# Two graph neural network layers over a dense 5120-node adjacency matrix

A Trainium2 kernel in raw Bass, and a series of changes to it. Each change is traced through the code, then its result is given.

The kernel normalizes `x`, forms `e_sb`, and accumulates a two-hop product with `adj` in the PSUM banks `H` over five superpanels of 1024 columns, each swept in ten row groups. Sync issues the loads of `turned` and `striped` and shares those of `strip_in` with scalar; tensor transposes blocks of `turned` into `TA`, scalar copies them to `turned_t`, and vector transposes `strip_in` into `strip_t`. While one superpanel is added into `H`, tensor builds the next one's column sums, weighted by `e_sb`, in `TT` through `share`. A second phase normalizes the result, streams `adj` again in units for a degree-scaled aggregation, and stores the output through gpsimd. Explicit semaphores with counts that grow per group and per superpanel order everything between engines.

## The inputs

The reference program's inputs, by name, type and shape:

~~~text
x: float32 [5120, 64]
adj: float32 [5120, 5120]
L0_gnn_W_u: float32 [64, 64]
L0_gnn_diag_u: float32 [2048]
L0_gnn_par_u: float32 [2]
L0_gnn_W_i: float32 [64, 64]
L0_gnn_diag_i: float32 [3072]
L0_gnn_par_i: float32 [2]
L0_gnn_ln_gamma: float32 [64]
L0_gnn_ln_beta: float32 [64]
L1_gnn_W: float32 [64, 128]
~~~

## The kernel

This version passes the check below.

~~~python
from contextlib import ExitStack
import concourse.bass as bass
from concourse import mybir
F32 = mybir.dt.float32
ALU = mybir.AluOpType
ACT = mybir.ActivationFunctionType
AX = mybir.AxisListType.X
P = 128
HALF = 64
BLK = 32
EPS = 1e-5
def gnn_kernel(nc, x, adj, w_u, diag_u, par_u, w_i, diag_i, par_i, gamma, beta, w_l1, out):
    N, E = x.shape
    N_USERS = diag_u.shape[0]
    assert E == HALF and w_l1.shape[0] == E
    TILES = N // P
    Q = 4
    GW = Q * P
    GROUPS = N // GW
    CW = 512
    CC = CW // P
    SW = CW // 4
    SUPER = N // (2 * CW)
    TURNS = GROUPS * CC + 1
    BANKS = GROUPS // 2
    CHUNKS = TILES // 8
    CT = 8
    QUARTER = N // 4
    UW = 256
    UNITS = QUARTER // UW
    UC = UW // BLK
    assert CC == Q and UNITS * 2 == GROUPS and CW == 2 * UW and N_USERS % (CT * P) == 0
    with ExitStack() as ctx:
        def sb(name, shape):
            return ctx.enter_context(nc.sbuf_tensor(name, shape, F32))
        def bank(name):
            return ctx.enter_context(nc.psum_tensor(name, [P, 512], F32))
        def sem(name):
            return ctx.enter_context(nc.semaphore(name))
        turned = sb("turned", [P, GROUPS, Q, CW])
        striped = sb("striped", [P, 2, Q, CW])
        unit_in = turned[:, :, :, :].rearrange("p (s a) q c -> p s (a q c)", s=UNITS).rearrange(
            "p s (b c) -> p s b c", c=UW)
        last_in = striped[:, :, :, :].rearrange("p a q c -> p (a q c)").rearrange(
            "p (b c) -> p b c", c=UW)
        unit_t = sb("unit_t", [P, 2, UC, GW])
        turned_t = unit_t[:, 0, :, :].rearrange("p (s c) r -> p s c r", s=2)
        strip_t = unit_t[:, 1, :, :].rearrange("p (s c) r -> p s c r", s=2)
        work = sb("work", [P, 3 * TILES * E])
        cen, sq, h0 = (work[:, i * TILES * E:(i + 1) * TILES * E].rearrange("p (t e) -> p t e", e=E)
                       for i in range(3))
        f_cols = h0
        strip_in = work[:, 0:2 * GW // BLK * SW].rearrange("p (s b c) -> p s b c", s=2, c=SW)
        xs = sb("xs", [P, TILES, E])
        res = sb("res", [P, TILES, E])
        e_sb = sb("e_sb", [P, TILES, E])
        f_sb = e_sb
        hT = sb("hT", [P, BANKS, GW])
        junk = hT[:, 1:5, :]
        degp = sb("degp", [P, 2 * SUPER, TILES])
        rdeg = sb("rdeg", [P, TILES])
        h0T = unit_t[:, 0, 0, :].rearrange("p (j r) -> p j r", j=Q)
        w_user = unit_t[:, 0, 1, 0:P]
        w_item = unit_t[:, 0, 1, P:2 * P]
        wl = unit_t[0:E, 0, 2, 0:2 * E]
        wl_sw = unit_t[0:E, 0, 2, 2 * E:4 * E]
        diag = unit_t[0:TILES, 0, 3, 0:P]
        tT = sb("tT", [P, CW])
        t_sb = sb("t_sb", [P, CC, 2, E])
        ident = sb("ident", [P, P])
        center = sb("center", [P, P])
        zero_w = sb("zero_w", [P, E])
        w1T = sb("w1T", [P, P])
        w2T = sb("w2T", [P, E])
        par = sb("par", [P, 4])
        parp = sb("parp", [P, 2])
        scale = sb("scale", [P, TILES])
        gam = sb("gam", [P, E])
        bet = sb("bet", [P, E])
        s1 = sb("s1", [P, TILES])
        s2 = sb("s2", [P, TILES])
        rs = sb("rs", [P, TILES])
        sn = sb("sn", [P, TILES])
        after = 0
        def place(n):
            nonlocal after
            after += n
            assert after <= 2 * TILES * E
            return work[:, after - n:after]
        stage = place(2 * Q * E).rearrange("p (u q e) -> p u q e", u=2, q=Q)
        fT = place(2 * 2 * P).rearrange("p (u j r) -> p u j r", u=2, j=2)
        nT = place(2 * GW).rearrange("p (u r) -> p u r", u=2)
        o1 = place(Q * E).rearrange("p (q e) -> p q e", q=Q)
        o2 = place(Q * E).rearrange("p (q e) -> p q e", q=Q)
        obuf = place(2 * Q * E).rearrange("p (u q e) -> p u q e", u=2, q=Q)
        H = [bank(f"H{b}") for b in range(BANKS)]
        TT = bank("TT")
        TA = [bank("TA0"), bank("TA1")]
        x_full = [sem(f"x_full{c}") for c in range(CHUNKS)]
        const_full = sem("const_full")
        turned_full = [sem(f"turned_full{R}") for R in range(GROUPS)]
        striped_full = [sem(f"striped_full{k}") for k in range(2)]
        strip_full = [sem(f"strip_full{k}") for k in range(2)]
        last_full = sem("last_full")
        unit_full = [sem(f"unit_full{s}") for s in range(UNITS)]
        ident_step = sem("ident_step")
        zeros_ready = sem("zeros_ready")
        zeros_used = sem("zeros_used")
        consts_ready = sem("consts_ready")
        dve_chain = sem("dve_chain")
        pool_chain = sem("pool_chain")
        const_t = sem("const_t")
        cen_ready = sem("cen_ready")
        sq_ready = sem("sq_ready")
        var_ready = sem("var_ready")
        std_ready = sem("std_ready")
        h0_ready = sem("h0_ready")
        h0T_psum = sem("h0T_psum")
        h0T_ready = sem("h0T_ready")
        hw_psum = sem("hw_psum")
        e_ready = sem("e_ready")
        res_ready = sem("res_ready")
        blocks_t = sem("blocks_t")
        t_psum = sem("t_psum")
        turn_full = sem("turn_full")
        turned_used = sem("turned_used")
        strip_t_full = sem("strip_t_full")
        strip_used = sem("strip_used")
        shared = sem("shared")
        tT_ready = sem("tT_ready")
        deg_turned = sem("deg_turned")
        deg_striped = sem("deg_striped")
        sum_ready = sem("sum_ready")
        hT_ready = sem("hT_ready")
        hc_psum = sem("hc_psum")
        hsq_ready = sem("hsq_ready")
        hstd_ready = sem("hstd_ready")
        hvar_ready = sem("hvar_ready")
        c1_ready = sem("c1_ready")
        c1sq_ready = sem("c1sq_ready")
        c1var_ready = sem("c1var_ready")
        c1std_ready = sem("c1std_ready")
        f_ready = sem("f_ready")
        fcols_dve = sem("fcols_dve")
        fcols_act = sem("fcols_act")
        unit_t_full = sem("unit_t_full")
        unit_used = sem("unit_used")
        nT_ready = sem("nT_ready")
        stage_ready = sem("stage_ready")
        fT_psum = sem("fT_psum")
        fT_ready = sem("fT_ready")
        out_psum = sem("out_psum")
        o1_ready = sem("o1_ready")
        o2_ready = sem("o2_ready")
        obuf_ready = sem("obuf_ready")
        stored = [sem("stored0"), sem("stored1")]
        x_v = x.rearrange("(c p) e -> p c e", p=P)
        a_panel = adj.rearrange("(r q p) c -> r p q c", q=Q, p=P)
        a_strip = adj.rearrange("(b k) c -> k b c", k=BLK)
        out_v = out.rearrange("(c p) e -> p c e", p=P)
        def both(ap, n):
            return ap.unsqueeze(2).to_broadcast([P, n, E])
        def rows(ap, n):
            return ap.unsqueeze(1).to_broadcast([P, n, E])
        def tiles(k):
            return slice(CT * k, CT * k + CT)
        def strips(eng, g, dst, col, quarter, blocks):
            w = dst.shape[2]
            cols = slice(col + g * quarter, col + g * quarter + w) if isinstance(col, int) \
                else bass.ds(col + g * quarter, w)
            return eng.dma_start(dst[BLK * g:BLK * g + BLK, :, :], a_strip[:, blocks, cols])
        def group_blocks(R):
            n = GW // BLK
            return slice(n * R, n * R + n) if isinstance(R, int) else bass.ds(R * n, n)
        def turn(R, c):
            return R * CC + c + (1 if R or c >= 2 else 0)
        block = ctx.enter_context(nc.Block())
        @block.sync
        def _(sp):
            for k in range(CHUNKS):
                sp.dma_start(xs[:, tiles(k), :], x_v[:, tiles(k), :]).then_inc(x_full[k], 16)
            def load_turned(R, col):
                sp.dma_start(turned[:, R, :, :], a_panel[R][:, :, col]).then_inc(turned_full[R], 16)
            def load_striped(R, col):
                sp.dma_start(striped[:, R % 2, :, :], a_panel[R][:, :, col]).then_inc(striped_full[R % 2], 16)
            order = [2, 3, 5, 6, 7, 8, 9, 10, 10, 10]
            for R in range(GROUPS):
                for r in range(order[R - 1] if R else 0, order[R]):
                    if r < GROUPS:
                        load_turned(r, slice(0, CW))
                if R >= 2:
                    sp.wait_ge(shared, Q * (R - 1))
                    sp.wait_ge(deg_striped, Q * (R - 1))
                load_striped(R, slice(CW, 2 * CW))
                if R == 6:
                    sp.wait_ge(h0_ready, CHUNKS)
                    for g in range(2):
                        strips(sp, g, strip_in[:, 0, :, :], CW, SW, group_blocks(0)).then_inc(strip_full[0], 16)
            with sp.Fori(0, SUPER - 1) as i:
                for R in range(GROUPS):
                    before = sp.snap(i * TILES + Q * (GROUPS + R - 1))
                    col = sp.snap(i * (2 * CW) + 3 * CW)
                    sp.wait_ge(shared, before)
                    sp.wait_ge(deg_striped, before)
                    load_striped(R, bass.ds(col, CW))
                    read = sp.snap(i * TILES + Q * (R + 1))
                    col = sp.snap(i * (2 * CW) + 2 * CW)
                    sp.wait_ge(blocks_t, read)
                    sp.wait_ge(deg_turned, read)
                    load_turned(R, bass.ds(col, CW))
                    free = sp.snap(i * GROUPS + R)
                    cols = [sp.snap(i * (2 * CW) + ((CW if R < GROUPS - 1 else 3 * CW) + g * SW)) for g in range(2)]
                    sp.wait_ge(strip_t_full, free)
                    for g in range(2):
                        strips(sp, g, strip_in[:, (R + 1) % 2, :, :], cols[g], 0, group_blocks((R + 1) % GROUPS))\
                            .then_inc(strip_full[(R + 1) % 2], 16)
            sp.wait_ge(shared, SUPER * TILES)
            sp.wait_ge(deg_striped, SUPER * TILES)
            sp.wait_ge(deg_turned, SUPER * TILES)
            for R in range(GROUPS):
                if R < GROUPS - 1:
                    sp.wait_ge(strip_t_full, (SUPER - 1) * GROUPS + R)
                    for g in range(2):
                        strips(sp, g, strip_in[:, (R + 1) % 2, :, :], (2 * SUPER - 1) * CW, SW,
                               group_blocks(R + 1)).then_inc(strip_full[(R + 1) % 2], 16)
                if R == 0:
                    for g in range(2):
                        strips(sp, g, last_in, (UNITS - 1) * UW, QUARTER, group_blocks(GROUPS - 1))\
                            .then_inc(last_full, 16)
                if R % 2:
                    m = R // 2
                    sp.wait_ge(blocks_t, (SUPER - 1) * TILES + Q * (R + 1))
                    for g in range(2):
                        strips(sp, g, unit_in[:, m, :, :], m * UW, QUARTER, group_blocks(0))\
                            .then_inc(unit_full[m], 16)
            def load_units(R, n=UNITS):
                for v in range(n):
                    sp.wait_ge(unit_t_full, R * (2 * UNITS) + (2 * (v + 1) - 2 * UNITS))
                    for g in range(2):
                        strips(sp, g, unit_in[:, v, :, :], v * UW, QUARTER, group_blocks(R))\
                            .then_inc(unit_full[v], 16)
            with sp.Fori(1, GROUPS - 1) as R:
                load_units(R)
            load_units(GROUPS - 1, UNITS - 1)
            for s in range(2):
                sp.wait_ge(stored[s], 16 * (GROUPS // 2))
        @block.gpsimd
        def _(pool):
            pool.memset(ident[:, :], 0.0).then_inc(ident_step, 1)
            pool.memset(zero_w[:, :], 0.0).then_inc(zeros_ready, 1)
            pool.memset(hT[:, 0, :], 0.0).then_inc(zeros_ready, 1)
            pool.memset(center[:, :], 0.0).then_inc(ident_step, 1)
            pool.wait_ge(ident_step, 2)
            pool.affine_select(out=ident[:, :], in_=ident[:, :], compare_op=ALU.not_equal, fill=1.0,
                               base=0, pattern=[[-1, P]], channel_multiplier=1).then_inc(ident_step, 1)
            pool.wait_ge(const_full, 16 * 14)
            for k in range(CHUNKS):
                pool.wait_ge(h0_ready, k + 1)
                pool.tensor_tensor(res[:, tiles(k), :], xs[:, tiles(k), :], h0[:, tiles(k), :], ALU.add)\
                    .then_inc(pool_chain, 1)
                pool.wait_ge(pool_chain, k + 1)
                pool.tensor_tensor(res[:, tiles(k), :], res[:, tiles(k), :], rows(bet[:, :], CT), ALU.add)\
                    .then_inc(res_ready, 1)
            pool.wait_ge(f_ready, CHUNKS)
            for u in range(2):
                pool.tensor_copy(stage[:, u, :, :], f_sb[:, Q * u:Q * u + Q, :]).then_inc(stage_ready, 1)
            def store(R, u):
                pool.wait_ge(obuf_ready, R + 1)
                t = slice(Q * R, Q * R + Q) if isinstance(R, int) else bass.ds(R * Q, Q)
                pool.dma_start(out_v[:, t, :], obuf[:, u, :, :]).then_inc(stored[u], 16)
            with pool.Fori(0, GROUPS // 2 - 1) as it:
                for u in range(2):
                    store(it * 2 + u, u)
                    pool.wait_ge(fT_psum, it * 2 + (u + 1))
                    pool.tensor_copy(stage[:, u, :, :], f_sb[:, bass.ds(it * (2 * Q) + (2 + u) * Q, Q), :])\
                        .then_inc(stage_ready, 1)
            for u in range(2):
                store(GROUPS - 2 + u, u)
        @block.tensor
        def _(pe):
            pe.wait_ge(ident_step, 3)
            pe.wait_ge(zeros_ready, 2)
            for R in range(GROUPS):
                a = HALF * (R % 2)
                mm = pe.matmul(H[R // 2][a:a + HALF, :], zero_w[:, :], hT[:, 0, :], start=True, stop=False,
                               skip_group_check=True)
            mm.then_inc(zeros_used, 1)
            pe.wait_ge(const_full, 16 * 14)
            pe.transpose(TA[0][:, 0:TILES], diag[:, :], ident[0:TILES, 0:TILES])
            pe.transpose(TA[0][:, 64:128], wl[:, :], ident[0:E, 0:E])
            pe.transpose(TA[0][:, 128:192], wl_sw[:, :], ident[0:E, 0:E]).then_inc(const_t, 1)
            pe.wait_ge(consts_ready, 1)
            for k in range(CHUNKS):
                pe.wait_ge(h0_ready, k + 1)
                if k:
                    pe.wait_ge(h0T_ready, k)
                for j in range(Q):
                    pair = h0[:, CT * k + 2 * j:CT * k + 2 * j + 2, :].rearrange("p t e -> p (t e)")
                    mm = pe.transpose(TA[0][:, j * P:(j + 1) * P], pair, ident[:, :])
                mm.then_inc(h0T_psum, 1)
                pe.wait_ge(h0T_ready, k + 1)
                if k:
                    pe.wait_ge(e_ready, k)
                w = w_user if CT * k * P < N_USERS else w_item
                for j in range(Q):
                    mm = pe.matmul(TA[1][:, j * P:(j + 1) * P], h0T[:, j, :], w[:, :], start=True, stop=True)
                mm.then_inc(hw_psum, 1)
            def share_turned(R, q):
                return pe.matmul(TT[0:HALF, :], e_sb[:, Q * R + q, :], turned[:, R, q, :],
                                 start=(R == 0 and q == 0), stop=(R == GROUPS - 1 and q == Q - 1),
                                 skip_group_check=True)
            def share_striped(R, q):
                return pe.matmul(TT[HALF:P, :], e_sb[:, Q * R + q, :], striped[:, R % 2, q, :],
                                 start=(R == 0 and q == 0), stop=(R == GROUPS - 1 and q == Q - 1),
                                 skip_group_check=True)
            def wait_loads(i1, R):
                pe.wait_ge(turned_full[R], i1 * 16)
                pe.wait_ge(striped_full[R % 2], (i1 - 1) * (16 * UNITS) + (16 * (R // 2) + 16))
            def share(i1, R):
                wait_loads(i1, R)
                for q in range(Q):
                    share_turned(R, q)
                    mm = share_striped(R, q)
                mm.then_inc(shared, Q)
            def turn_blocks(i, R, c):
                k = turn(R, c)
                if k >= 2:
                    pe.wait_ge(turn_full, i * TURNS + (k - 1))
                elif not (isinstance(i, int) and i == 0):
                    pe.wait_ge(turn_full, i * TURNS)
                for q in range(Q):
                    mm = pe.transpose(TA[k % 2][:, q * P:(q + 1) * P],
                                      turned[:, R, q, c * P:(c + 1) * P], ident[:, :])
                mm.then_inc(blocks_t, 1)
            def add_turned(R, c):
                a = HALF * (R % 2)
                mm = pe.matmul(H[R // 2][a:a + HALF, :], t_sb[:, c, 0, :], turned_t[:, R % 2, c, :],
                               start=False, stop=False, skip_group_check=True)
                if c == CC - 1:
                    mm.then_inc(turned_used, 1)
            def add_strip(R, c, last):
                a = HALF * (R % 2)
                mm = pe.matmul(H[R // 2][a:a + HALF, :], t_sb[:, c, 1, :], strip_t[:, R % 2, c, :],
                               start=False, stop=last and c == CC - 1, skip_group_check=True)
                if c == CC - 1:
                    mm.then_inc(sum_ready if last and R == GROUPS - 1 else strip_used, 1)
            def superpanel(i, last=False):
                for R in range(GROUPS):
                    turn_blocks(i, R, 0)
                    turn_blocks(i, R, 1)
                    if R == 0:
                        pe.wait_ge(tT_ready, i * 2 + 2)
                        pe.wait_ge(turn_full, i * TURNS + 1)
                        for c in range(CC):
                            mm = pe.transpose(TA[0][:, c * P:(c + 1) * P], tT[:, c * P:(c + 1) * P],
                                              ident[:, :])
                        mm.then_inc(t_psum, 1)
                    else:
                        pe.wait_ge(turn_full, i * TURNS + (turn(R - 1, CC - 1) + 1))
                        if R > 1:
                            pe.wait_ge(strip_t_full, i * GROUPS + (R - 1))
                        for c in range(CC):
                            add_turned(R - 1, c)
                            if R > 1:
                                add_strip(R - 2, c, last)
                    turn_blocks(i, R, 2)
                    turn_blocks(i, R, 3)
                    if R and not last:
                        share(i + 2, R - 1)
                pe.wait_ge(turn_full, i * TURNS + TURNS)
                pe.wait_ge(strip_t_full, i * GROUPS + (GROUPS - 1))
                for c in range(CC):
                    add_turned(GROUPS - 1, c)
                    add_strip(GROUPS - 2, c, last)
                pe.wait_ge(strip_t_full, i * GROUPS + GROUPS)
                if last:
                    for c in range(CC):
                        add_strip(GROUPS - 1, c, last)
                else:
                    wait_loads(i + 2, GROUPS - 1)
                    for c in range(CC):
                        add_strip(GROUPS - 1, c, last)
                        share_turned(GROUPS - 1, c)
                    for q in range(Q):
                        mm = share_striped(GROUPS - 1, q)
                    mm.then_inc(shared, Q)
            for R in range(GROUPS):
                if R % 2 == 0:
                    pe.wait_ge(e_ready, R // 2 + 1)
                share(1, R)
            with pe.Fori(0, SUPER - 1) as i:
                superpanel(i)
            superpanel(SUPER - 1, last=True)
            mid = [TA[0], TA[1], TT, H[0], H[1]]
            for b in range(BANKS):
                pe.wait_ge(hT_ready, b + 1)
                for q in range(Q):
                    mm = pe.matmul(mid[b][:, q * P:(q + 1) * P], hT[:, b, q * P:(q + 1) * P],
                                   center[:, :], start=True, stop=True)
                mm.then_inc(hc_psum, 1)
            def group_out_t(R1, u):
                pe.wait_ge(stage_ready, R1)
                if not (isinstance(R1, int) and R1 == 1):
                    pe.wait_ge(fT_ready, R1 - 1)
                for j in range(2):
                    mm = pe.transpose(TA[0][:, j * P:(j + 1) * P],
                                      stage[:, u, 2 * j:2 * j + 2, :].rearrange("p t e -> p (t e)"),
                                      ident[:, :])
                mm.then_inc(fT_psum, 1)
            def group_out(R1, u):
                pe.wait_ge(fT_ready, R1)
                pe.wait_ge(nT_ready, R1)
                if not (isinstance(R1, int) and R1 == 1):
                    pe.wait_ge(o2_ready, R1 - 1)
                for j in range(2):
                    pe.matmul(TA[1][:, j * P:(j + 1) * P], fT[:, u, j, :], w1T[:, :], start=True, stop=True)
                for q in range(Q):
                    mm = pe.matmul(TA[1][:, (Q + q) * E:(Q + q + 1) * E], nT[:, u, q * P:(q + 1) * P],
                                   w2T[:, :], start=True, stop=True)
                mm.then_inc(out_psum, 1)
            def group_b(R, u, first=False):
                for v in range(UNITS):
                    m = R * UNITS + v
                    pe.wait_ge(unit_t_full, m * 2 + 2)
                    if v == 0 and not first:
                        pe.wait_ge(nT_ready, R - 1)
                    for c in range(UC):
                        a = HALF * (c % 2)
                        mm = pe.matmul(H[u][a:a + HALF, :], f_cols[:, UC * v + c, :],
                                       unit_t[:, (UNITS * u + v) % 2, c, :], start=(v == 0 and c < 2),
                                       stop=(v == UNITS - 1 and c >= UC - 2), skip_group_check=True)
                    mm.then_inc(unit_used, 1)
                    if v == 1:
                        group_out_t(R + 1, u)
                    if v == 3 and not (isinstance(R, int) and R == 0):
                        group_out(R, 1 - u)
            pe.wait_ge(fcols_dve, 1)
            pe.wait_ge(fcols_act, 1)
            group_b(0, 0, first=True)
            group_b(1, 1, first=True)
            with pe.Fori(1, GROUPS // 2) as it:
                group_b(it * 2, 0)
                group_b(it * 2 + 1, 1)
            group_out(GROUPS, 1)
        @block.scalar
        def _(act):
            small = [(diag[0:N_USERS // P, :], diag_u.rearrange("(c p) -> c p", p=P)),
                     (diag[N_USERS // P:TILES, :], diag_i.rearrange("(c p) -> c p", p=P)),
                     (par[:, 0:2], par_u.partition_broadcast(P)), (par[:, 2:4], par_i.partition_broadcast(P)),
                     (gam[:, :], gamma.partition_broadcast(P)), (bet[:, :], beta.partition_broadcast(P)),
                     (w_user[0:E, 0:E], w_u), (w_user[E:P, E:P], w_u),
                     (w_item[0:E, 0:E], w_i), (w_item[E:P, E:P], w_i),
                     (wl[:, 0:E], w_l1[:, 0:E]), (wl[:, E:], w_l1[:, E:]),
                     (wl_sw[:, 0:E], w_l1[:, E:]), (wl_sw[:, E:], w_l1[:, 0:E])]
            assert len(small) == 14
            for dst, src in small:
                act.dma_start(dst, src).then_inc(const_full, 16)
            for k in range(CHUNKS):
                act.wait_ge(cen_ready, k + 1)
                act.activation(sq[:, tiles(k), :], cen[:, tiles(k), :], ACT.Square).then_inc(sq_ready, 1)
                act.wait_ge(var_ready, k + 1)
                act.activation(s2[:, tiles(k)], s1[:, tiles(k)], ACT.Sqrt).then_inc(std_ready, 1)
                act.wait_ge(h0T_psum, k + 1)
                if k:
                    act.wait_ge(hw_psum, k)
                act.copy(h0T[:, :, :], TA[0][:, :].rearrange("p (j r) -> p j r", j=Q)).then_inc(h0T_ready, 1)
            def degrees(i2, R, q0, n, first=False):
                for q in range(q0, q0 + n):
                    if not first or R:
                        act.wait_ge(deg_striped, Q * R + q - (Q - 1) if first else i2 * (TILES // 2) + (Q * R + q - (Q - 1)))
                    place = degp[:, i2 + 1, Q * R + q:Q * R + q + 1] if isinstance(i2, int) else \
                        degp[:, bass.ds(i2 + 1, 1), Q * R + q:Q * R + q + 1].rearrange("p a b -> p (a b)")
                    act.activation(junk[:, q, :], striped[:, R % 2, q, :], ACT.Copy, accum_out=place)                        .then_inc(deg_striped, 1)
            def to_sbuf(i, R, c):
                k = turn(R, c)
                act.wait_ge(blocks_t, i * TILES + (CC * R + c + 1))
                if c == 0:
                    if R >= 2:
                        act.wait_ge(turned_used, i * GROUPS + (R - 1))
                    elif not (isinstance(i, int) and i == 0):
                        act.wait_ge(turned_used, i * GROUPS)
                act.copy(turned_t[:, R % 2, c, :], TA[k % 2][:, :]).then_inc(turn_full, 1)
            def superpanel(i, last=False):
                act.wait_ge(shared, i * TILES + TILES)
                act.copy(tT[0:HALF, :], TT[0:HALF, :]).then_inc(tT_ready, 1)
                act.copy(tT[HALF:P, :].rearrange("p (c g k) -> p g c k", g=4, c=CC),
                         TT[HALF:P, :].rearrange("p (g c k) -> p g c k", g=4, c=CC)).then_inc(tT_ready, 1)
                for R in range(GROUPS):
                    to_sbuf(i, R, 0)
                    to_sbuf(i, R, 1)
                    if R == 0:
                        act.wait_ge(t_psum, i + 1)
                        act.copy(t_sb[:, :, :, :], TA[0][:, :].rearrange("p (c w e) -> p c w e", c=CC, w=2))\
                            .then_inc(turn_full, 1)
                    elif not last:
                        act.wait_ge(striped_full[(R - 1) % 2], i * (16 * UNITS) + (16 * UNITS + 16 * ((R - 1) // 2) + 16))
                        degrees(i * 2 + 2, R - 1, 0, 2)
                    to_sbuf(i, R, 2)
                    to_sbuf(i, R, 3)
                    if R and not last:
                        degrees(i * 2 + 2, R - 1, 2, 2)
                    if not (last and R == GROUPS - 1):
                        act.wait_ge(strip_t_full, i * GROUPS + R)
                        for g in range(2, 4):
                            strips(act, g, strip_in[:, (R + 1) % 2, :, :],
                                   i * (2 * CW) + (CW if R < GROUPS - 1 else 3 * CW), SW,
                                   group_blocks((R + 1) % GROUPS)).then_inc(strip_full[(R + 1) % 2], 16)
                    if last and R == 0:
                        act.wait_ge(shared, SUPER * TILES)
                        act.wait_ge(deg_striped, SUPER * TILES)
                        for g in range(2, 4):
                            strips(act, g, last_in, (UNITS - 1) * UW, QUARTER, group_blocks(GROUPS - 1))\
                                .then_inc(last_full, 16)
                    if last and R % 2:
                        act.wait_ge(blocks_t, i * TILES + CC * (R + 1))
                        act.wait_ge(deg_turned, SUPER * TILES)
                        for g in range(2, 4):
                            strips(act, g, unit_in[:, R // 2, :, :], R // 2 * UW, QUARTER, group_blocks(0))\
                                .then_inc(unit_full[R // 2], 16)
                if not last:
                    act.wait_ge(striped_full[(GROUPS - 1) % 2], i * (16 * UNITS) + 2 * 16 * UNITS)
                    degrees(i * 2 + 2, GROUPS - 1, 0, Q)
            act.wait_ge(zeros_used, 1)
            for R in range(GROUPS):
                act.wait_ge(striped_full[R % 2], 16 * (R // 2) + 16)
                degrees(0, R, 0, Q, first=True)
                if R == 6:
                    act.wait_ge(h0_ready, CHUNKS)
                    for g in range(2, 4):
                        strips(act, g, strip_in[:, 0, :, :], CW, SW, group_blocks(0)).then_inc(strip_full[0], 16)
            with act.Fori(0, SUPER - 1) as i:
                superpanel(i)
            superpanel(SUPER - 1, last=True)
            act.wait_ge(sum_ready, 1)
            for b in range(BANKS):
                act.copy(hT[:, b, :], H[b][:, :]).then_inc(hT_ready, 1)
            mid = [TA[0], TA[1], TT, H[0], H[1]]
            for b in range(BANKS):
                act.wait_ge(hc_psum, b + 1)
                act.activation(sq[:, tiles(b), :].rearrange("p (h q) e -> p q h e", h=2),
                               mid[b][:, :].rearrange("p (q h e) -> p q h e", q=Q, h=2),
                               ACT.Square).then_inc(hsq_ready, 1)
            act.wait_ge(hvar_ready, 1)
            act.activation(s2[:, :], s1[:, :], ACT.Sqrt).then_inc(hstd_ready, 1)
            for b in range(BANKS):
                act.wait_ge(c1_ready, b + 1)
                act.activation(sq[:, tiles(b), :], cen[:, tiles(b), :], ACT.Square).then_inc(c1sq_ready, 1)
            act.wait_ge(c1var_ready, 1)
            act.activation(s2[:, :], s1[:, :], ACT.Sqrt).then_inc(c1std_ready, 1)
            act.wait_ge(f_ready, CHUNKS)
            for g in range(1):
                for q in range(4):
                    cp = act.copy(f_cols[BLK * g:BLK * g + BLK, :, :].rearrange("p (a q) e -> p a q e", q=4)[:, :, q, :],
                                  f_sb[BLK * q:BLK * q + BLK, 10 * g:10 * g + 10, :])
            cp.then_inc(fcols_act, 1)
            def group_b(R, u, loads=UNITS, first=False):
                for v in range(UNITS):
                    if v < loads:
                        act.wait_ge(unit_t_full, R * (2 * UNITS) + 2 * (v + 1))
                        for g in range(2, 4):
                            strips(act, g, unit_in[:, v, :, :], v * UW, QUARTER, group_blocks(R + 1))\
                                .then_inc(unit_full[v], 16)
                    if v == 2:
                        act.wait_ge(fT_psum, R + 1)
                        if not first:
                            act.wait_ge(out_psum, R - 1)
                        act.copy(fT[:, u, :, :], TA[0][:, 0:2 * P].rearrange("p (j r) -> p j r", j=2))\
                            .then_inc(fT_ready, 1)
                act.wait_ge(unit_used, R * UNITS + UNITS)
                act.copy(nT[:, u, :], H[u][:, :]).then_inc(nT_ready, 1)
            group_b(0, 0, first=True)
            group_b(1, 1, first=True)
            with act.Fori(1, GROUPS // 2 - 1) as it:
                group_b(it * 2, 0)
                group_b(it * 2 + 1, 1)
            group_b(GROUPS - 2, 0, loads=UNITS - 1)
            group_b(GROUPS - 1, 1, loads=0)
        @block.vector
        def _(dve):
            chain = [0]
            def link(ins):
                chain[0] += 1
                ins.then_inc(dve_chain, 1)
                dve.wait_ge(dve_chain, chain[0])
            def inverse(t):
                link(dve.reciprocal(rs[:, t], s2[:, t]))
                link(dve.tensor_tensor(sn[:, t], rs[:, t], rs[:, t], ALU.mult))
                link(dve.tensor_tensor(sn[:, t], sn[:, t], s1[:, t], ALU.mult))
                link(dve.tensor_scalar(sn[:, t], sn[:, t], -0.5, 1.5, ALU.mult, ALU.add))
                link(dve.tensor_tensor(rs[:, t], rs[:, t], sn[:, t], ALU.mult))
            dve.wait_ge(ident_step, 3)
            for a in (0, HALF):
                link(dve.memset(center[a:a + HALF, a:a + HALF], -1.0 / E))
            for w in (w_user, w_item, w1T):
                dve.memset(w[0:E, E:P], 0.0)
                link(dve.memset(w[E:P, 0:E], 0.0))
            link(dve.tensor_tensor(center[:, :], center[:, :], ident[:, :], ALU.add))
            def constants():
                dve.wait_ge(const_t, 1)
                dve.wait_ge(const_full, 16 * 14)
                link(dve.tensor_copy(w1T[0:E, 0:E], TA[0][0:E, 64:128]))
                link(dve.tensor_copy(w1T[E:P, E:P], TA[0][E:P, 128:192]))
                link(dve.tensor_copy(w2T[0:E, :], TA[0][0:E, 128:192]))
                link(dve.tensor_copy(w2T[E:P, :], TA[0][E:P, 64:128]))
                link(dve.tensor_tensor(parp[:, :], par[:, 0:4:2], par[:, 1:4:2], ALU.mult))
                NU = N_USERS // P
                link(dve.tensor_scalar(scale[:, 0:NU], TA[0][:, 0:NU], parp[:, 0:1], None, ALU.mult))
                dve.tensor_scalar(scale[:, NU:TILES], TA[0][:, NU:TILES], parp[:, 1:2], None, ALU.mult)\
                    .then_inc(consts_ready, 1)
            def normalize(k):
                t = tiles(k)
                dve.wait_ge(x_full[k], 16)
                link(dve.tensor_reduce(s1[:, t], xs[:, t, :], AX, ALU.add))
                link(dve.tensor_scalar(s1[:, t], s1[:, t], 1.0 / E, None, ALU.mult))
                dve.tensor_tensor(cen[:, t, :], xs[:, t, :], both(s1[:, t], CT), ALU.subtract)\
                    .then_inc(cen_ready, 1)
                dve.wait_ge(sq_ready, k + 1)
                link(dve.tensor_reduce(s1[:, t], sq[:, t, :], AX, ALU.add))
                dve.tensor_scalar(s1[:, t], s1[:, t], 1.0 / E, EPS, ALU.mult, ALU.add).then_inc(var_ready, 1)
                dve.wait_ge(std_ready, k + 1)
                inverse(t)
                dve.scalar_tensor_tensor(h0[:, t, :], cen[:, t, :], 0.0, both(rs[:, t], CT), ALU.max,
                                         ALU.mult).then_inc(h0_ready, 1)
            def embed(k):
                t = tiles(k)
                dve.wait_ge(hw_psum, k + 1)
                link(dve.tensor_tensor(e_sb[:, t, :], TA[1][:, :].rearrange("p (t e) -> p t e", t=CT),
                                       both(scale[:, t], CT), ALU.mult))
                dve.tensor_tensor(e_sb[:, t, :], e_sb[:, t, :], h0[:, t, :], ALU.add).then_inc(e_ready, 1)
            for k in range(CHUNKS):
                normalize(k)
                if k == 0:
                    constants()
                else:
                    embed(k - 1)
            embed(CHUNKS - 1)
            def degrees(i2, i1, R):
                dve.wait_ge(turned_full[R], i1 * 16)
                place = degp[:, i2, Q * R:Q * R + Q] if isinstance(i2, int) else \
                    degp[:, bass.ds(i2, 1), Q * R:Q * R + Q].rearrange("p j q -> p (j q)")
                dve.tensor_reduce(place, turned[:, R, :, :], AX, ALU.add).then_inc(deg_turned, Q)
            def superpanel(i, last=False):
                for R in range(GROUPS):
                    dve.wait_ge(strip_full[R % 2], i * (64 * UNITS) + (64 * (R // 2) + 64))
                    if R >= 2:
                        dve.wait_ge(strip_used, i * GROUPS + (R - 1))
                    elif not (isinstance(i, int) and i == 0):
                        dve.wait_ge(strip_used, i * GROUPS)
                    dve.transpose(strip_t[:, R % 2, :, :].rearrange("p c (b k) -> p b c k", k=BLK),
                                  strip_in[:, R % 2, :, :].rearrange("p b (c k) -> p b c k", k=BLK))\
                        .then_inc(strip_t_full, 1)
                    if R and not last:
                        degrees(i * 2 + 2, i + 2, R - 1)
                if not last:
                    degrees(i * 2 + 2, i + 2, GROUPS - 1)
            for R in range(GROUPS):
                degrees(0, 1, R)
            with dve.Fori(0, SUPER - 1) as i:
                superpanel(i)
            superpanel(SUPER - 1, last=True)
            def transpose_unit(src, k):
                for half in range(2):
                    b = slice(half * (GW // BLK // 2), (half + 1) * (GW // BLK // 2))
                    r = slice(half * (GW // 2), (half + 1) * (GW // 2))
                    dve.transpose(unit_t[:, k, :, r].rearrange("p c (b k) -> p b c k", k=BLK),
                                  src[:, b, :].rearrange("p b (c k) -> p b c k", k=BLK))\
                        .then_inc(unit_t_full, 1)
            dve.wait_ge(deg_turned, SUPER * TILES)
            dve.wait_ge(deg_striped, SUPER * TILES)
            link(dve.tensor_reduce(rdeg[:, :], degp[:, :, :].rearrange("p j c -> p c j"), AX, ALU.add))
            link(dve.tensor_scalar(rdeg[:, :], rdeg[:, :], 1.0, None, ALU.add))
            link(dve.reciprocal(rdeg[:, :], rdeg[:, :]))
            dve.wait_ge(sum_ready, 1)
            for m in range(2):
                dve.wait_ge(unit_full[m], 64)
                transpose_unit(unit_in[:, m, :, :], m)
            mid = [TA[0], TA[1], TT, H[0], H[1]]
            for b in range(BANKS):
                dve.wait_ge(hsq_ready, b + 1)
                link(dve.tensor_reduce(s1[:, tiles(b)], sq[:, tiles(b), :], AX, ALU.add))
            dve.tensor_scalar(s1[:, :], s1[:, :], 1.0 / E, EPS, ALU.mult, ALU.add).then_inc(hvar_ready, 1)
            dve.wait_ge(hstd_ready, 1)
            inverse(slice(0, TILES))
            dve.wait_ge(res_ready, CHUNKS)
            for b in range(BANKS):
                t = tiles(b)
                for h in range(2):
                    th = slice(CT * b + Q * h, CT * b + Q * h + Q)
                    link(dve.tensor_tensor(cen[:, th, :], mid[b][:, :].rearrange("p (q h e) -> p h q e", q=Q, h=2)[:, h],
                                           both(rs[:, th], Q), ALU.mult))
                link(dve.tensor_tensor(cen[:, t, :], cen[:, t, :], rows(gam[:, :], CT), ALU.mult))
                link(dve.tensor_tensor(xs[:, t, :], cen[:, t, :], res[:, t, :], ALU.add))
                link(dve.tensor_reduce(s1[:, t], xs[:, t, :], AX, ALU.add))
            link(dve.tensor_scalar(s1[:, :], s1[:, :], 1.0 / E, None, ALU.mult))
            for b in range(BANKS):
                t = tiles(b)
                dve.tensor_tensor(cen[:, t, :], xs[:, t, :], both(s1[:, t], CT), ALU.subtract).then_inc(c1_ready, 1)
            for b in range(BANKS):
                t = tiles(b)
                dve.wait_ge(c1sq_ready, b + 1)
                link(dve.tensor_reduce(s1[:, t], sq[:, t, :], AX, ALU.add))
            dve.tensor_scalar(s1[:, :], s1[:, :], 1.0 / E, EPS, ALU.mult, ALU.add).then_inc(c1var_ready, 1)
            dve.wait_ge(c1std_ready, 1)
            inverse(slice(0, TILES))
            for b in range(BANKS):
                t = tiles(b)
                dve.scalar_tensor_tensor(f_sb[:, t, :], cen[:, t, :], 0.0, both(rs[:, t], CT), ALU.max,
                                         ALU.mult).then_inc(f_ready, 1)
            dve.wait_ge(f_ready, CHUNKS)
            for g in range(1, 4):
                for q in range(4):
                    cp = dve.tensor_copy(f_cols[BLK * g:BLK * g + BLK, :, :].rearrange("p (a q) e -> p a q e", q=4)[:, :, q, :],
                                         f_sb[BLK * q:BLK * q + BLK, 10 * g:10 * g + 10, :])
            cp.then_inc(fcols_dve, 1)
            def group_out(R1, R_half, u, first=False):
                cols = TA[1][:, :].rearrange("p (w q e) -> p w q e", q=Q, w=2)
                dve.wait_ge(out_psum, R1)
                if not (isinstance(R1, int) and R1 == 1):
                    dve.wait_ge(obuf_ready, R1 - 1)
                t = slice(Q * R1 - Q, Q * R1) if isinstance(R1, int) else bass.ds(R1 * Q - Q, Q)
                dve.tensor_tensor(o1[:, :, :], cols[:, 1, :, :], both(rdeg[:, t], Q), ALU.mult)\
                    .then_inc(o1_ready, 1)
                dve.tensor_tensor(o2[:, :, :], cols[:, 0, :, :], xs[:, t, :], ALU.add).then_inc(o2_ready, 1)
                dve.wait_ge(o1_ready, R1)
                dve.wait_ge(o2_ready, R1)
                if not first:
                    dve.wait_ge(stored[u], R_half * 16)
                dve.tensor_tensor(obuf[:, u, :, :], o1[:, :, :], o2[:, :, :], ALU.add).then_inc(obuf_ready, 1)
            def units_ahead(R, u, loads, n=UNITS):
                for w in range(2, 2 + n):
                    if n < UNITS and w == UNITS - 1:
                        dve.wait_ge(last_full, 64)
                    else:
                        dve.wait_ge(unit_full[w % UNITS], loads + w // UNITS * 64)
                    dve.wait_ge(unit_used, R * UNITS + (w - 1))
                    src = last_in if n < UNITS and w == UNITS - 1 else unit_in[:, w % UNITS, :, :]
                    transpose_unit(src, (UNITS * u + w) % 2)
            units_ahead(0, 0, 64)
            units_ahead(1, 1, 128)
            group_out(1, 0, 0, first=True)
            units_ahead(2, 0, 192)
            group_out(2, 0, 1, first=True)
            with dve.Fori(1, GROUPS // 2 - 1) as it:
                units_ahead(it * 2 + 1, 1, it * 128 + 128)
                group_out(it * 2 + 1, it, 0)
                units_ahead(it * 2 + 2, 0, it * 128 + 192)
                group_out(it * 2 + 2, it, 1)
            units_ahead(GROUPS - 1, 1, 64 * GROUPS, n=UNITS - 2)
            group_out(GROUPS - 1, GROUPS // 2 - 1, 0)
            group_out(GROUPS, GROUPS // 2 - 1, 1)
_INS = ['x', 'adj', 'L0_gnn_W_u', 'L0_gnn_diag_u', 'L0_gnn_par_u', 'L0_gnn_W_i', 'L0_gnn_diag_i',
        'L0_gnn_par_i', 'L0_gnn_ln_gamma', 'L0_gnn_ln_beta', 'L1_gnn_W']
_OUTS = [((5120, 64), 'float32')]
def kernel(**inputs):
    import numpy as _np
    import concourse.bacc as _bacc
    from concourse import mybir as _mybir
    from concourse.bass_utils import run_bass_kernel_spmd as _run
    nc = _bacc.Bacc("TRN2", target_bir_lowering=False, num_devices=1)
    arrays, args = {}, []
    for name in _INS:
        a = _np.ascontiguousarray(inputs[name])
        arrays[f"in_{name}_dram"] = a
        args.append(nc.dram_tensor(f"in_{name}_dram", a.shape, _mybir.dt.from_np(a.dtype), kind="ExternalInput").ap())
    for i, (shape, dtype) in enumerate(_OUTS):
        dt = _mybir.dt.from_np(_np.dtype(dtype))
        args.append(nc.dram_tensor(f"out_{i}_dram", shape, dt, kind="ExternalOutput").ap())
    gnn_kernel(nc, *args)
    r = _run(nc, [arrays], core_ids=[0])
    got = tuple(r.results[0][f"out_{i}_dram"] for i in range(len(_OUTS)))
    return got[0]
~~~

## The check

Each version is built for the chip and then run in the instruction-level simulator with its race detector on. The run must end, and the outputs must be finite and agree with the reference within bounds. A version can fail by a data race (a PSUM bank conflict among them), a semaphore race, a deadlock, NaN or inf, wrong values, a read of memory that it has not written, or a refusal by the build. The simulator fills memory that was never written with NaN and refuses most reads of bytes that still belong to an earlier tile.

## Change 1, to the kernel above

~~~diff
--- before.py
+++ after.py
@@ -321,7 +321,7 @@
                 for q in range(Q):
                     share_turned(R, q)
                     mm = share_striped(R, q)
-                mm.then_inc(shared, Q)
+                mm.then_inc(shared, 1)
             def turn_blocks(i, R, c):
                 k = turn(R, c)
                 if k >= 2:
@@ -354,7 +354,7 @@
                         for c in range(CC):
                             mm = pe.transpose(TA[0][:, c * P:(c + 1) * P], tT[:, c * P:(c + 1) * P],
                                               ident[:, :])
-                        mm.then_inc(t_psum, 1)
+                        mm.then_inc(blocks_t, 1)
                     else:
                         pe.wait_ge(turn_full, i * TURNS + (turn(R - 1, CC - 1) + 1))
                         if R > 1:
~~~

The change makes `share` raise `shared` by 1 instead of `Q`, and makes the transposes of `tT` raise `blocks_t` instead of `t_psum`. Two things are to be checked: whether `shared` reaches each threshold that the sync and scalar engines wait for, and whether `t_psum` and `blocks_t` each reach their awaited counts only after the matching transposes into `TA`.

In the prologue sync loads `striped` groups 0 and 1 without waiting; at R = 2 `sp.wait_ge(shared, Q * (R - 1))` asks for 4. `share(1, 0)` and `share(1, 1)` have their data, since `turned` groups 0 and 1 are issued on pass 0. With a step of 1 they leave `shared` at 2. `share(1, 2)` calls `wait_loads(1, 2)`, which asks `striped_full[0]` for 16 + 16 = 32; group 0 gave it 16. The other 16 comes from `load_striped` at R = 2, which sync issues after its wait. Sync stands at 2 of 4 and needs two more shares; tensor stands at 16 of 32 and needs sync's load. Neither moves.

The second place holds another fault. The transposes of `tT` now give `blocks_t` a 41st count per superpanel, and `act.wait_ge(t_psum, i + 1)` has lost its increment. That wait lies inside scalar `superpanel`, which opens with `act.wait_ge(shared, i * TILES + TILES)`, a count of 40. The prologue's circle keeps `shared` at 2, so it is met first.

Verdict: it deadlocks.

Result: the version deadlocked.

~~~text
DeadlockException: Deadlock detected!
simulate(): machine quiescent with 39 timeline(s) still parked — deadlock:
  Core 0: SP waits for PE, PE waits for SP.
  The program has branches, so an instruction said to be still to come may never run.
  Core 0: SP is stuck at I-65 (Even
~~~

## Change 2, to the kernel above

~~~diff
--- before.py
+++ after.py
@@ -474,11 +474,8 @@
             def to_sbuf(i, R, c):
                 k = turn(R, c)
                 act.wait_ge(blocks_t, i * TILES + (CC * R + c + 1))
-                if c == 0:
-                    if R >= 2:
-                        act.wait_ge(turned_used, i * GROUPS + (R - 1))
-                    elif not (isinstance(i, int) and i == 0):
-                        act.wait_ge(turned_used, i * GROUPS)
+                if c == 0 and R >= 2:
+                    act.wait_ge(turned_used, i * GROUPS + (R - 1))
                 act.copy(turned_t[:, R % 2, c, :], TA[k % 2][:, :]).then_inc(turn_full, 1)
             def superpanel(i, last=False):
                 act.wait_ge(shared, i * TILES + TILES)
~~~

The change keeps the `turned_used` wait in `to_sbuf` only for `R >= 2`, dropping the one taken at groups 0 and 1 of later superpanels. Two things are to be checked: whether the `shared` wait opening scalar `superpanel` follows the previous superpanel's last `add_turned` reads of `turned_t`, and whether both `turned_t` slots are free when `to_sbuf` reaches groups 0 and 1.

`shared` gains 40 in the prologue and 40 in each superpanel that is not the last. Scalar opens superpanel i on 40i + 40, so for i of 1 or more that count needs the final `mm.then_inc(shared, Q)` of tensor superpanel i - 1. Its `mm` is `share_striped(GROUPS - 1, q)` with q = 3, issued after every `add_turned(GROUPS - 1, c)`. The Trainium skill's TensorE page says matmuls start and finish in program order, so all `add_turned` reads of that superpanel are over when scalar passes.

`turned_t` has two slots, chosen by `R % 2`. Slot 0 was last read by `add_turned` for group 8 and slot 1 for group 9, and both precede that increment. Groups 0 and 1 therefore write free slots. Group 2 is the first to reuse a slot within the superpanel, and it waits for `turned_used` at 10i + 1, the end of `add_turned(0, 3)`. At i = 0 the bytes under `turned_t` held `h0T` and the weights, whose matmuls tensor issued before the prologue's shares, so 40 covers them too.

Verdict: it passes the check.

Result: the version passed the check.

## Change 3, to the kernel above

~~~diff
--- before.py
+++ after.py
@@ -29,7 +29,7 @@
     UW = 256
     UNITS = QUARTER // UW
     UC = UW // BLK
-    assert CC == Q and UNITS * 2 == GROUPS and CW == 2 * UW and N_USERS % (CT * P) == 0
+    assert UNITS * 2 == GROUPS and CW == 2 * UW and N_USERS % (CT * P) == 0
     with ExitStack() as ctx:
         def sb(name, shape):
             return ctx.enter_context(nc.sbuf_tensor(name, shape, F32))
@@ -59,19 +59,19 @@
         junk = hT[:, 1:5, :]
         degp = sb("degp", [P, 2 * SUPER, TILES])
         rdeg = sb("rdeg", [P, TILES])
-        h0T = unit_t[:, 0, 0, :].rearrange("p (j r) -> p j r", j=Q)
-        w_user = unit_t[:, 0, 1, 0:P]
-        w_item = unit_t[:, 0, 1, P:2 * P]
-        wl = unit_t[0:E, 0, 2, 0:2 * E]
-        wl_sw = unit_t[0:E, 0, 2, 2 * E:4 * E]
-        diag = unit_t[0:TILES, 0, 3, 0:P]
+        h0T = sb("h0T", [P, Q, P])
         tT = sb("tT", [P, CW])
         t_sb = sb("t_sb", [P, CC, 2, E])
         ident = sb("ident", [P, P])
         center = sb("center", [P, P])
         zero_w = sb("zero_w", [P, E])
+        w_user = sb("w_user", [P, P])
+        w_item = sb("w_item", [P, P])
+        wl = sb("wl", [E, 2 * E])
+        wl_sw = sb("wl_sw", [E, 2 * E])
         w1T = sb("w1T", [P, P])
         w2T = sb("w2T", [P, E])
+        diag = sb("diag", [TILES, P])
         par = sb("par", [P, 4])
         parp = sb("parp", [P, 2])
         scale = sb("scale", [P, TILES])
~~~

The change gives `h0T`, `w_user`, `w_item`, `wl`, `wl_sw` and `diag` their own SBUF tensors instead of views of `unit_t`, and drops `CC == Q` from the assert. Two things are to be checked: whether the added tensors fit in each SBUF partition beside `turned`, `unit_t` and `work`, and whether every use of the six names matches its new shape.

Per partition, `turned` takes 81,920 bytes, `striped` 16,384, `unit_t` 32,768, `work` 30,720, and `xs`, `res`, `e_sb` and `hT` 10,240 each: 202,752. `degp` and `rdeg` make it 204,512. The new `h0T`, with `tT` and `t_sb`, adds 6,144; `ident`, `center` and `zero_w` add 1,280; `w_user` adds 512, giving 212,448. The Trainium skill's SBUF page leaves about 208 KiB, 212,992 bytes, once 16 KiB of DMA scratch is taken from 224 KiB. `w_item` would climb to 212,960, within 32 bytes of a figure given only as approximate, so the space gives out there or at `wl`, the next declaration. The declarations behind it, from `wl` to `sn`, ask for another 3,640, which no reading of the figure holds.

The uses do match the shapes: `h0T[:, j, :]` indexes `[P, Q, P]`, `w[0:E, E:P]` fits `[P, P]`, `wl[:, E:]` fits `[E, 2 * E]`, and `diag[:, :]` has `TILES` rows. `CC` and `Q` are both 4, so the shortened assert hides nothing. The allocation alone stops the build.

Verdict: the build refuses it.

Result: the version was refused by the build.

~~~text
AssertionError: ran out of SBUF while allocating tensor w_item (dt.float32[128, 128]); need 512B, have 384B (base=228960, top=229344)
  line 768, in kernel: gnn_kernel(nc, *args)
  line 69, in gnn_kernel: w_item = sb("w_item", [P, P])
  line 35, in sb: return ctx.enter_context(nc.sbuf_tensor(name, shape, F32))
~~~

## Change 4, to the kernel above

~~~diff
--- before.py
+++ after.py
@@ -208,9 +208,11 @@
                     sp.wait_ge(blocks_t, read)
                     sp.wait_ge(deg_turned, read)
                     load_turned(R, bass.ds(col, CW))
-                    free = sp.snap(i * GROUPS + R)
+                    if R:
+                        free = sp.snap(i * GROUPS + R)
                     cols = [sp.snap(i * (2 * CW) + ((CW if R < GROUPS - 1 else 3 * CW) + g * SW)) for g in range(2)]
-                    sp.wait_ge(strip_t_full, free)
+                    if R:
+                        sp.wait_ge(strip_t_full, free)
                     for g in range(2):
                         strips(sp, g, strip_in[:, (R + 1) % 2, :, :], cols[g], 0, group_blocks((R + 1) % GROUPS))\
                             .then_inc(strip_full[(R + 1) % 2], 16)
@@ -326,8 +328,6 @@
                 k = turn(R, c)
                 if k >= 2:
                     pe.wait_ge(turn_full, i * TURNS + (k - 1))
-                elif not (isinstance(i, int) and i == 0):
-                    pe.wait_ge(turn_full, i * TURNS)
                 for q in range(Q):
                     mm = pe.transpose(TA[k % 2][:, q * P:(q + 1) * P],
                                       turned[:, R, q, c * P:(c + 1) * P], ident[:, :])
@@ -470,7 +470,8 @@
                         act.wait_ge(deg_striped, Q * R + q - (Q - 1) if first else i2 * (TILES // 2) + (Q * R + q - (Q - 1)))
                     place = degp[:, i2 + 1, Q * R + q:Q * R + q + 1] if isinstance(i2, int) else \
                         degp[:, bass.ds(i2 + 1, 1), Q * R + q:Q * R + q + 1].rearrange("p a b -> p (a b)")
-                    act.activation(junk[:, q, :], striped[:, R % 2, q, :], ACT.Copy, accum_out=place)                        .then_inc(deg_striped, 1)
+                    act.activation(junk[:, q, :], striped[:, R % 2, q, :], ACT.Copy, accum_out=place)\
+                        .then_inc(deg_striped, 1)
             def to_sbuf(i, R, c):
                 k = turn(R, c)
                 act.wait_ge(blocks_t, i * TILES + (CC * R + c + 1))
@@ -500,7 +501,8 @@
                     if R and not last:
                         degrees(i * 2 + 2, R - 1, 2, 2)
                     if not (last and R == GROUPS - 1):
-                        act.wait_ge(strip_t_full, i * GROUPS + R)
+                        if R:
+                            act.wait_ge(strip_t_full, i * GROUPS + R)
                         for g in range(2, 4):
                             strips(act, g, strip_in[:, (R + 1) % 2, :, :],
                                    i * (2 * CW) + (CW if R < GROUPS - 1 else 3 * CW), SW,
~~~

The change drops the `strip_t_full` waits before the group 0 strip loads on sync and scalar, and the `turn_full` wait in `turn_blocks` for `k < 2`. Two things are to be checked: whether the remaining `blocks_t` waits order those loads after the previous superpanel's last read of `strip_in` slot 1, and whether `TA` is drained before `turn_blocks` rewrites it.

Slot 1 of `strip_in` is last read by vector's transpose at R = 9 of superpanel i - 1, which brings `strip_t_full` to 10i. Tensor waits for that count near the end of the same superpanel, at `pe.wait_ge(strip_t_full, i * GROUPS + GROUPS)`. `blocks_t` rises 40 times per superpanel, so 40i + 4 needs all four `turn_blocks` of group 0 in superpanel i, which tensor issues after that wait. Sync waits for `read` = 40i + 4 before its group 0 strip load, and scalar passes the same count in `to_sbuf(i, 0, 3)`. Both loads follow the read. At i = 0 slot 1 covers `cen` and `sq`, released by the `h0_ready` waits at R = 6.

Each superpanel makes 41 copies that raise `turn_full`. Tensor's own stream holds `pe.wait_ge(turn_full, i * TURNS + TURNS)` before the last `add_turned`, so 41i is reached before k = 0 and k = 1 of superpanel i. At i = 0 tensor has already waited for `h0T_ready` at 5, which drains `TA[0]`, and `e_ready` at 5, which drains `TA[1]`.

Verdict: it passes the check.

Result: the version passed the check.

## Change 5, on top of change 2

~~~diff
--- before.py
+++ after.py
@@ -183,7 +183,7 @@
                 sp.dma_start(turned[:, R, :, :], a_panel[R][:, :, col]).then_inc(turned_full[R], 16)
             def load_striped(R, col):
                 sp.dma_start(striped[:, R % 2, :, :], a_panel[R][:, :, col]).then_inc(striped_full[R % 2], 16)
-            order = [2, 3, 5, 6, 7, 8, 9, 10, 10, 10]
+            order = [2, 10, 10, 10, 10, 10, 10, 10, 10, 10]
             for R in range(GROUPS):
                 for r in range(order[R - 1] if R else 0, order[R]):
                     if r < GROUPS:
@@ -326,8 +326,6 @@
                 k = turn(R, c)
                 if k >= 2:
                     pe.wait_ge(turn_full, i * TURNS + (k - 1))
-                elif not (isinstance(i, int) and i == 0):
-                    pe.wait_ge(turn_full, i * TURNS)
                 for q in range(Q):
                     mm = pe.transpose(TA[k % 2][:, q * P:(q + 1) * P],
                                       turned[:, R, q, c * P:(c + 1) * P], ident[:, :])
@@ -497,7 +495,8 @@
                     if R and not last:
                         degrees(i * 2 + 2, R - 1, 2, 2)
                     if not (last and R == GROUPS - 1):
-                        act.wait_ge(strip_t_full, i * GROUPS + R)
+                        if R:
+                            act.wait_ge(strip_t_full, i * GROUPS + R)
                         for g in range(2, 4):
                             strips(act, g, strip_in[:, (R + 1) % 2, :, :],
                                    i * (2 * CW) + (CW if R < GROUPS - 1 else 3 * CW), SW,
@@ -641,8 +640,8 @@
                     dve.wait_ge(strip_full[R % 2], i * (64 * UNITS) + (64 * (R // 2) + 64))
                     if R >= 2:
                         dve.wait_ge(strip_used, i * GROUPS + (R - 1))
-                    elif not (isinstance(i, int) and i == 0):
-                        dve.wait_ge(strip_used, i * GROUPS)
+                    elif R == 0:
+                        dve.wait_ge(shared, i * TILES + TILES)
                     dve.transpose(strip_t[:, R % 2, :, :].rearrange("p c (b k) -> p b c k", k=BLK),
                                   strip_in[:, R % 2, :, :].rearrange("p b (c k) -> p b c k", k=BLK))\
                         .then_inc(strip_t_full, 1)
~~~

The change issues the remaining first `turned` loads at group 1, drops early-group waits on tensor and scalar, and replaces vector's early `strip_used` waits with one on `shared`. Two things are to be checked: whether that `shared` wait is reachable and follows the previous superpanel's `add_strip` reads of `strip_t`, and whether scalar's group 0 load follows the last read of `strip_in` slot 1.

Vector waits at R = 0 for `shared` at 40i + 40. At i = 0 the prologue's ten shares give 40, and they need loads, `e_ready` and scalar's `degrees`, none of which wait for a strip transpose. Later, the count needs the end of tensor superpanel i - 1, whose largest demand on vector's strips is `strip_t_full` at 10i; vector has issued those ten transposes already. The incrementing `share_striped` follows `add_strip` of groups 8 and 9, the last readers of the two `strip_t` slots. The Trainium skill's TensorE page has matmuls finish in program order, so both slots are free, and R = 1 follows the same wait on vector's queue.

Scalar loads slot 1 of `strip_in` at R = 0 after `to_sbuf(i, 0, 3)` has seen `blocks_t` at 40i + 4. Tensor issues those transposes after its wait for `strip_t_full` at 10i, the count of vector's group 9 read of slot 1. The dropped `turn_full` wait repeats one for 41i that tensor passes at the end of superpanel i - 1. The new `order` still issues groups 0 to 9 once each.

Verdict: it passes the check.

Result: the version passed the check.

## Change 6, on top of change 4

~~~diff
--- before.py
+++ after.py
@@ -475,11 +475,8 @@
             def to_sbuf(i, R, c):
                 k = turn(R, c)
                 act.wait_ge(blocks_t, i * TILES + (CC * R + c + 1))
-                if c == 0:
-                    if R >= 2:
-                        act.wait_ge(turned_used, i * GROUPS + (R - 1))
-                    elif not (isinstance(i, int) and i == 0):
-                        act.wait_ge(turned_used, i * GROUPS)
+                if c == 0 and R >= 2:
+                    act.wait_ge(turned_used, i * GROUPS + (R - 1))
                 act.copy(turned_t[:, R % 2, c, :], TA[k % 2][:, :]).then_inc(turn_full, 1)
             def superpanel(i, last=False):
                 act.wait_ge(shared, i * TILES + TILES)
@@ -501,8 +498,7 @@
                     if R and not last:
                         degrees(i * 2 + 2, R - 1, 2, 2)
                     if not (last and R == GROUPS - 1):
-                        if R:
-                            act.wait_ge(strip_t_full, i * GROUPS + R)
+                        act.wait_ge(strip_t_full, i * GROUPS + R)
                         for g in range(2, 4):
                             strips(act, g, strip_in[:, (R + 1) % 2, :, :],
                                    i * (2 * CW) + (CW if R < GROUPS - 1 else 3 * CW), SW,
@@ -646,8 +642,8 @@
                     dve.wait_ge(strip_full[R % 2], i * (64 * UNITS) + (64 * (R // 2) + 64))
                     if R >= 2:
                         dve.wait_ge(strip_used, i * GROUPS + (R - 1))
-                    elif not (isinstance(i, int) and i == 0):
-                        dve.wait_ge(strip_used, i * GROUPS)
+                    elif R == 0:
+                        dve.wait_ge(shared, i * TILES + TILES)
                     dve.transpose(strip_t[:, R % 2, :, :].rearrange("p c (b k) -> p b c k", k=BLK),
                                   strip_in[:, R % 2, :, :].rearrange("p b (c k) -> p b c k", k=BLK))\
                         .then_inc(strip_t_full, 1)
~~~

The change drops the early-group `turned_used` waits in `to_sbuf`, restores scalar's group 0 `strip_t_full` wait, and replaces vector's early `strip_used` waits with one on `shared`. Two things are to be checked: whether vector's `shared` wait is reachable and follows the previous superpanel's `add_strip` reads of `strip_t`, and whether scalar's `shared` wait follows the `add_turned` reads of `turned_t`.

`shared` is 40 after the prologue, whose shares depend on loads, `e_ready` and scalar's `degrees` and on no strip transpose. Each further 40 closes at the end of a tensor superpanel, so vector's wait for 40i + 40 asks for the end of superpanel i - 1. That end asks `strip_t_full` for 10i, which vector's ten earlier transposes supply. The wait is reachable. The increment sits on the last `share_striped`, issued after `add_strip` for groups 8 and 9, the last reads of the two `strip_t` slots; matmuls finish in program order, so both slots are free for R = 0 and R = 1.

Scalar's `act.wait_ge(shared, i * TILES + TILES)` names the same increment. `add_turned(GROUPS - 1, c)` stands ahead of that `share_striped`, and group 8's ahead of it, so slots 0 and 1 of `turned_t` are read out before `to_sbuf` writes groups 0 and 1. From R = 2 on, `turned_used` at 10i + R - 1 guards each reuse. Scalar's restored `strip_t_full` wait asks for 10i at R = 0, a count tensor has already passed before the `blocks_t` increments scalar has just seen.

Verdict: it passes the check.

Result: the version passed the check.
